# A change to a kernel

A Trainium2 kernel in Tile. Each change is traced through the code before it is run; then its result is given, and at the end why.

## The kernel

This version passes the check below. Parts that the changes do not touch are left out, as marked.

~~~python
from contextlib import ExitStack
import concourse.bass as bass
import concourse.tile as tile
from concourse import mybir
from concourse.masks import make_identity
from concourse._compat import with_exitstack
F32 = mybir.dt.float32
BF16 = mybir.dt.bfloat16
I32 = mybir.dt.int32
U32 = mybir.dt.uint32
AF = mybir.ActivationFunctionType
ALU = mybir.AluOpType
AX = mybir.AxisListType
PSUM = bass.MemoryType.PSUM
ENG = mybir.EngineType
P = 128
# ... lines 17 to 19 left out
def kernel_body(
    ctx: ExitStack,
    tc: tile.TileContext,
    x: bass.AP,
    ctx_in: bass.AP,
    g_xattn: bass.AP,
    g_ffn: bass.AP,
    ln_gamma: bass.AP,
    ln_beta: bass.AP,
    w_q: bass.AP,
    w_kv: bass.AP,
    w_out: bass.AP,
    b_out: bass.AP,
    gate: bass.AP,
    gate_w: bass.AP,
    gate_b: bass.AP,
    expert_w: bass.AP,
    expert_b: bass.AP,
    out: bass.AP,
):
    nc = tc.nc
    B, S, D = x.shape
    SK = ctx_in.shape[1]
    INNER = w_q.shape[1]
    DH = 64
    H = INNER // DH
    NPAIR = H // 2
    NC = D // P
    NE = expert_w.shape[0]
    NG = gate_w.shape[0]
    assert NPAIR * P == INNER and NPAIR == 8
    W2 = 2 * SK
    COLS = H * SK
    NKC = -(-(COLS + 1) // P)
    KLAST = COLS + 1 - (NKC - 1) * P
    PADC = NKC * P
    TPB = S // P
    NT = B * TPB
    T = NT * P
    SCALE = DH ** -0.5
    ROW = 528
    NRB = 9
# ... lines 62 to 68 stand in the diff
    oft = of.rearrange("(t p) d -> t p d", p=P)
    const = ctx.enter_context(tc.tile_pool(name="const", bufs=1))
# ... lines 71 to 77 stand in the diff
        return ps_m.tile([P, 512], F32, tag="mm", name=name)
    ident = const.tile([P, P], F32, name="ident")
    make_identity(nc, ident)
    eps_t = const.tile([P, 1], F32, name="eps_t")
    nc.gpsimd.memset(eps_t, EPS)
    eps2_t = const.tile([P, 1], F32, name="eps2_t")
    nc.gpsimd.memset(eps2_t, EPS * EPS)
    ones_b = const.tile([P, P], BF16, name="ones_b")
    nc.gpsimd.memset(ones_b, 1.0)
    upper = const.tile([P, P], BF16, name="upper")
    nc.gpsimd.memset(upper, 1.0)
    nc.gpsimd.affine_select(
        upper, upper, pattern=[[1, P]], compare_op=ALU.is_gt, fill=0.0,
        base=0, channel_multiplier=-1,
    )
    iota_e = const.tile([P, NG], F32, name="iota_e")
    nc.gpsimd.iota(iota_e, [[1, NG]], base=0, channel_multiplier=0, allow_small_or_imprecise_dtypes=True)
    rowoff = const.tile([1, 2 * NG], BF16, name="rowoff")
    nc.gpsimd.memset(rowoff, float(BIG))
    for k in range(2):
        for e in range(NE):
            nc.gpsimd.memset(rowoff[:, k * NG + e : k * NG + e + 1], float(e * CAP))
    tokid = const.tile([P, NT], I32, name="tokid")
    nc.gpsimd.iota(tokid, [[P, NT]], base=0, channel_multiplier=1)
    onehot = const.tile([P, P], F32, name="onehot")
    nc.gpsimd.memset(onehot, 0.0)
    nc.gpsimd.memset(onehot[0:1, KLAST - 1 : KLAST], 1.0)
    attns = []
    for n in range(2):
        a = const.tile([P, COLS + 1], F32, name=f"attn{n}")
        nc.gpsimd.memset(a[:, COLS:], 1.0)
        attns.append(a)
    rows = []
    for n in range(NRB):
# ... lines 112 to 125 stand in the diff
    gbias = const.tile([P, NG], F32, name="gbias")
    bout = const.tile([P, D], F32, name="bout")
    nc.gpsimd.memset(bout, 0.0)
    gwb = const.tile([P, NG, D], F32, name="gwb")
    nc.gpsimd.dma_start(gam, ln_gamma.rearrange("(c p) -> p c", p=P))
    nc.gpsimd.dma_start(bet, ln_beta.rearrange("(c p) -> p c", p=P))
    for n, g in enumerate((g_xattn, gate, g_ffn)):
        nc.gpsimd.dma_start(gates[:, n : n + 1], g.partition_broadcast(P))
    nc.gpsimd.dma_start(gbias, gate_b.partition_broadcast(P))
    nc.gpsimd.dma_start(bout[0:1, :], b_out.unsqueeze(0))
    tg = const.tile([P, 3], F32, name="tg")
    nc.scalar.activation(tg, gates, AF.Tanh)
    gx = const.tile([P, 1], F32, name="gx")
    nc.vector.tensor_mul(gx, tg[:, 0:1], tg[:, 1:2])
    gf = tg[:, 2:3]
    big = const.tile([P, NE * NC * D], F32, name="big")
    we = big.rearrange("p (e c d) -> p e c d", e=NE, c=NC)
    o = 0
    wqT = big[:, o : o + NPAIR * D].rearrange("p (j d) -> p j d", j=NPAIR)
    o += NPAIR * D
    wout = big[:, o : o + NPAIR * D].rearrange("p (j d) -> p j d", j=NPAIR)
    o += NPAIR * D
    kT = big[:, o : o + NPAIR * B * SK].rearrange("p (j k) -> p j k", j=NPAIR)
    o += NPAIR * B * SK
    vT = big[:, o : o + NPAIR * B * SK].rearrange("p (j k) -> p j k", j=NPAIR)
    o += NPAIR * B * SK
    assert o <= NE * NC * D
    m_sb = const.tile([P, NC, COLS], F32, name="m_sb")
    vw = const.tile([P, NKC, D], F32, name="vw")
    with tc.tile_pool(name="setup", bufs=1) as sp, tc.tile_pool(name="wstream", bufs=4) as wsp:
        cn = sp.tile([SK, B, D], F32, name="cn")
        nc.sync.dma_start(cn, ctx_in.rearrange("b k d -> k b d"))
        cT = sp.tile([P, NC, B * SK], F32, name="cT")
        for c in range(NC):
            ptr = tr_tile(f"ctr{c}")
            for b in range(B):
                nc.tensor.transpose(
                    ptr[:, b, :SK], cn[:, b, c * P : (c + 1) * P], ident[:SK, :SK]
                )
            nc.vector.tensor_copy(
                cT[:, c, :].rearrange("p (b k) -> p b k", b=B), ptr[:, :, :SK]
            )
        for s in range(INNER // P):
            w = wsp.tile([P, NC, 2 * P], F32, tag="ws", name=f"wkv{s}")
# ... lines 170 to 172 left out
            for half in range(2):
                j = 2 * s + half
                pk = mm_tile(f"pkv{j}")
                for c in range(NC):
                    nc.tensor.matmul(
                        pk[:, : B * SK],
                        w[:, c, half * P : (half + 1) * P],
                        cT[:, c, :],
                        start=(c == 0),
                        stop=(c == NC - 1),
                    )
                dst = kT[:, j, :] if j < NPAIR else vT[:, j - NPAIR, :]
                if half:
                    nc.vector.tensor_copy(dst, pk[:, : B * SK])
                else:
                    nc.scalar.copy(dst, pk[:, : B * SK])
        for c in range(NC):
            w = wsp.tile([P, INNER], F32, tag="ws", name=f"wq{c}")
            nc.sync.dma_start(w, w_q[c * P : (c + 1) * P, :])
            for g in range(NPAIR // 4):
                ptr = tr_tile(f"qtr{c}_{g}")
                for jj in range(4):
                    j = 4 * g + jj
                    nc.tensor.transpose(ptr[:, jj, :], w[:, j * P : (j + 1) * P], ident)
                nc.vector.tensor_copy(
                    wqT[:, 4 * g : 4 * g + 4, c * P : (c + 1) * P], ptr
                )
        nc.sync.dma_start(wout, w_out.rearrange("(j p) n -> p j n", p=P))
    work = ctx.enter_context(tc.tile_pool(name="work", bufs=2))
    small = ctx.enter_context(tc.tile_pool(name="small", bufs=3))
    def fill_blk(v, b, src):
        for hh in range(2):
            r = slice(hh * DH, (hh + 1) * DH)
            nc.gpsimd.tensor_copy(
                v[r, :, hh * SK : (hh + 1) * SK], src[r, :, b * SK : (b + 1) * SK]
            )
    def build_m(b):
        for j0, j1 in ((0, 3), (3, 6), (6, 8)):
            for c in range(NC):
                pm = mm_tile(f"pm{b}_{c}_{j0}")
                for j in range(j0, j1):
                    nc.tensor.matmul(
                        pm[:, (j - j0) * W2 : (j - j0 + 1) * W2],
                        wqT[:, j, c * P : (c + 1) * P],
                        kblk[:, j, :],
                        start=True,
                        stop=True,
                    )
                nc.scalar.copy(m_sb[:, c, j0 * W2 : j1 * W2], pm[:, : (j1 - j0) * W2])
    def build_vw(b):
        for k in range(NKC):
            js = [j for j in range(NPAIR) if j * W2 < (k + 1) * P and (j + 1) * W2 > k * P]
            last = k == NKC - 1
            pv = mm_tile(f"pv{b}_{k}")
            for n, j in enumerate(js):
                a = j * GAP + P + k * P - j * W2
                nc.tensor.matmul(
                    pv,
                    vblk[:, a : a + P],
                    wout[:, j, :],
                    start=(n == 0),
                    stop=(n == len(js) - 1 and not last),
                )
# ... lines 236 to 242 stand in the diff
        nc.gpsimd.memset(t, 1.0)
        e12.append(t)
    def stile(tag, i, n=1, dt=F32):
        return small.tile([P, n], dt, tag=tag, name=f"{tag}_{i}")
    def load_x(i):
        xt = work.tile([P, D], F32, tag="x", name=f"x_{i}", bufs=5)
        nc.sync.dma_start(xt, xf[i])
        xs[i] = xt
    def norm_stats(key, src):
        st = stile("st" + key[0], key, 6)
        nc.vector.bn_stats(st, src)
        mv = stile("mv" + key[0], key, 2)
        nc.vector.bn_aggr(mv, st)
        mvs[key] = mv
    def norm_root(key):
        twice, mv = key[0] == "a", mvs[key]
        sd = stile("sd" + key[0], key)
        nc.scalar.activation(
            sd,
            mv[:, 1:2],
            AF.Sqrt,
            bias=eps2_t if twice else eps_t,
            scale=1.0 + EPS if twice else 1.0,
        )
        sds[key] = sd
    def norm_shift(key):
        mv, sd = mvs.pop(key), sds.pop(key)
        rs = stile("rs" + key[0], key)
        nc.vector.reciprocal(rs, sd)
        nb = stile("nb" + key[0], key)
        nc.vector.scalar_tensor_tensor(nb, mv[:, 0:1], -1.0, rs, ALU.mult, ALU.mult)
        norms[key] = rs, nb
    def norm_apply(key, dst, src):
        rs, nb = norms.pop(key)
        nc.scalar.activation(dst, src, AF.Identity, bias=nb, scale=rs)
    def input_transpose(i):
        y = ys.pop(i)
        ptr = tr_tile(f"xtr{i}")
        for c in range(NC):
            nc.tensor.transpose(ptr[:, c, :], y[:, c * P : (c + 1) * P], ident)
        xnT = work.tile([P, NC, P], F32, tag="xnT", name=f"xnT_{i}", bufs=2)
        for c in range(NC):
            nc.scalar.activation(
                xnT[:, c, :],
                ptr[:, c, :],
                AF.Identity,
                bias=bet[:, c : c + 1],
                scale=gam[:, c : c + 1],
            )
        xnTs[i] = xnT
    def heads(t):
# ... lines 294 to 300 stand in the diff
                scs[i][:, n0:n1],
                xnTs[i][:, c, :],
                m_sb[:, c, n0:n1],
                start=(c == 0),
                stop=(c == NC - 1),
            )
    def softmax_exp(i):
        s, a = heads(scs.pop(i)), heads(attns[i % 2])
        xnTs.pop(i)
        mx, nm, sm = (stile(t, i, H) for t in ("mx", "nmx", "sm"))
        nc.vector.tensor_reduce(mx, s, AX.X, ALU.max)
        nc.vector.tensor_scalar(nm, mx, -SCALE, None, ALU.mult)
        for h in range(H):
            nc.scalar.activation(
                a[:, h, :],
                s[:, h, :],
                AF.Exp,
                bias=nm[:, h : h + 1],
                scale=SCALE,
                accum_out=sm[:, h : h + 1],
            )
        smxs[i] = sm
    def softmax_div(i):
        a = heads(attns[i % 2])
        ri = stile("ri", i, H)
        nc.vector.reciprocal(ri, smxs.pop(i))
        nc.vector.tensor_tensor(
            a, a, ri.unsqueeze(2).to_broadcast([P, H, SK]), ALU.mult
        )
    def attn_transpose(i, g):
        attn = attns[i % 2]
        k0 = 4 * g
        n = min(4, NKC - k0)
        ptr = tr_tile(f"atr{i}_{g}")
        aT = work.tile([P, 4, P], F32, tag="aT", name=f"aT_{i}_{g}", bufs=3)
        for k in range(k0, k0 + n):
            m = KLAST if k == NKC - 1 else P
            nc.tensor.transpose(ptr[:m, k - k0, :], attn[:, k * P : k * P + m], ident)
        full = n if k0 + n < NKC else n - 1
        nc.scalar.copy(aT[:, :full, :], ptr[:, :full, :])
        if full < n:
            nc.scalar.copy(aT[:KLAST, full, :], ptr[:KLAST, full, :])
        aTs[i, g] = aT
    def attend(i):
        po = mm_tile(f"po{i}")
        for k in range(NKC):
            m = KLAST if k == NKC - 1 else P
            nc.tensor.matmul(
                po,
                aTs[i, k // 4][:m, k % 4, :],
                vw[:m, k, :],
                start=(k == 0),
                stop=(k == NKC - 1),
# ... lines 354 to 360 stand in the diff
    def gate_logits(i, e0, e1):
        if e0 == 0:
            pgs[i] = stile("pg", i, NG)
        for e in range(e0, e1):
            prod = work.tile([P, D], F32, tag="prod", name=f"prod_{i}_{e}", bufs=1)
            nc.vector.tensor_tensor_reduce(
                prod,
                hrs[i][:, :D],
                gwb[:, e, :],
                1.0,
                gbias[:, e : e + 1],
                ALU.mult,
                ALU.add,
                pgs[i][:, e : e + 1],
            )
    csum = [small.tile([P, 2, NG], BF16, tag="cs", name="cs_init")]
    nc.vector.memset(csum[0], 0.0)
    counted = {}
    def choose(i):
        pg = pgs.pop(i)
        v8, i8 = stile("v8", i, 8), stile("i8", i, 8, U32)
        nc.vector.max(v8, pg)
        nc.vector.max_index(i8, v8, pg)
        msk = small.tile([P, 2, NG], BF16, tag="msk", name=f"msk_{i}")
        nc.vector.tensor_tensor(
            msk,
            iota_e.unsqueeze(1).to_broadcast([P, 2, NG]),
            i8[:, 0:2].unsqueeze(2).to_broadcast([P, 2, NG]),
            ALU.is_equal,
        )
        c1 = small.tile([P, 2, NG], BF16, tag="cs", name=f"cs_{i}")
        nc.vector.tensor_tensor(c1, csum[0], msk, ALU.add)
        nc.scalar.activation(
            e12[i % 3][:, 1:2], v8[:, 0:1], AF.Exp, bias=v8[:, 1:2], scale=-1.0
        )
        nc.gpsimd.tensor_copy(hrs[i][:, D + 2 : D + 3].bitcast(I32), tokid[:, i : i + 1])
        i8s[i], msks[i], counted[i] = i8, msk, csum[0]
        csum[0] = c1
    def weigh(i):
        w2, dn, rd = stile("w2", i, 2), stile("dn", i), stile("rd", i)
        nc.vector.scalar_tensor_tensor(
            w2, i8s.pop(i)[:, 0:2], float(NE), e12[i % 3], ALU.is_lt, ALU.mult
        )
# ... lines 404 to 412 stand in the diff
        nc.tensor.matmul(
            pp[:, : 2 * NG],
            ones_b,
            counted.pop(i).rearrange("p k e -> p (k e)"),
# ... lines 417 to 422 stand in the diff
        )
        dst = small.tile([P, 2], I32, tag="dst", name=f"dst_{i}")
        with nc.allow_low_precision("row numbers are whole and below 2^24"):
            nc.vector.tensor_reduce(dst, pos, AX.X, ALU.add)
        for k in range(2):
            ins = nc.gpsimd.indirect_dma_start(
                out=hb[k],
                out_offset=bass.IndirectOffsetOnAxis(ap=dst[:, k : k + 1], axis=0),
                in_=hr[:, :].bitcast(I32),
                in_offset=None,
                bounds_check=NROWS - 1,
                oob_is_err=False,
# ... lines 435 to 440 stand in the diff
    def step(i):
        if is_tile(i + 4):
            load_x(i + 4)
        if is_tile(i + 1):
            if (i + 1) % TPB == 0:
                build_m((i + 1) // TPB)
            scores(i + 1, 0)
        if is_tile(i + 2):
            input_transpose(i + 2)
        for g in range(3):
            if is_tile(i):
                attn_transpose(i, g)
            if is_tile(i + 1) and g < 2:
                scores(i + 1, g + 1)
        if is_tile(i + 1):
            softmax_exp(i + 1)
        if is_tile(i):
            attend(i)
        if (i + 1) % TPB == 0 and is_tile(i + 1):
            build_vw((i + 1) // TPB)
        if is_tile(i - 1):
            gate_logits(i - 1, EARLY, NG)
            choose(i - 1)
        if is_tile(i + 4):
            norm_stats(f"a{i + 4}", xs[i + 4])
        if is_tile(i + 3):
            ys[i + 3] = work.tile([P, D], F32, tag="y", name=f"y_{i + 3}", bufs=2)
            norm_apply(f"a{i + 3}", ys[i + 3], xs[i + 3])
        if is_tile(i + 4):
            norm_root(f"a{i + 4}")
        if is_tile(i + 1):
            softmax_div(i + 1)
        if is_tile(i):
            residual(i)
            norm_stats(f"h{i}", x1s[i])
            norm_root(f"h{i}")
        if is_tile(i + 4):
# ... lines 478 to 483 stand in the diff
            hrs[i] = rows[i % NRB]
            norm_apply(f"h{i}", hrs[i][:, :D], x1s.pop(i))
            gate_logits(i, 0, EARLY)
        if (i + 2) % TPB == TPB // 2 and i + 2 < NT - TPB:
# ... lines 488 to 592 stand in the diff
            in_=of,
            in_offset=bass.IndirectOffsetOnAxis(ap=tok, axis=0),
            bounds_check=T - 1,
            oob_is_err=False,
        )
# ... lines 598 to 648 stand in the diff
            out_offset=bass.IndirectOffsetOnAxis(ap=tok, axis=0),
            in_=acc,
            in_offset=None,
            bounds_check=T - 1,
            oob_is_err=False,
        )
# ... lines 655 to 726 stand in the diff
    'L0_ffn_gate_w', 'L0_ffn_gate_b', 'L0_ffn_expert_w', 'L0_ffn_expert_b',
]
_OUTS = [((4, 2048, 512), 'float32')]
def kernel(**inputs):
    import numpy as _np
    import concourse.bacc as _bacc
    import concourse.tile as _tile
    from concourse import mybir as _mybir
    from concourse.bass_utils import run_bass_kernel_spmd as _run
    nc = _bacc.Bacc("TRN2", target_bir_lowering=False, num_devices=1)
    arrays, args = {}, []
    for name in _INS:
        a = _np.ascontiguousarray(inputs[name])
        arrays[f"in_{name}_dram"] = a
        args.append(nc.dram_tensor(f"in_{name}_dram", a.shape, _mybir.dt.from_np(a.dtype), kind="ExternalInput").ap())
    for i, (shape, dtype) in enumerate(_OUTS):
        dt = _mybir.dt.from_np(_np.dtype(dtype))
        args.append(nc.dram_tensor(f"out_{i}_dram", shape, dt, kind="ExternalOutput").ap())
    with _tile.TileContext(nc) as tc:
        kernel_body(tc, *args)
    r = _run(nc, [arrays], core_ids=[0])
    got = tuple(r.results[0][f"out_{i}_dram"] for i in range(len(_OUTS)))
    return got[0]
~~~

## The check

Each version is built for the chip and then run in the instruction-level simulator with its race detector on. The run must end, and the outputs must be finite and agree with the reference within bounds. A version can fail by a data race, a semaphore race, a deadlock, NaN or inf, wrong values, a read of memory that it has not written, or a refusal by the build. The simulator fills memory that was never written with NaN and refuses most reads of bytes that still belong to an earlier tile. Tile gives a tile its slot at its first write; tiles of one tag take their slots in the order in which the code first writes them, while other ready work may be reordered; a deadlock over slots is found when the kernel is built.

## Change 1, to the kernel above

~~~diff
--- before.py
+++ after.py
@@ -62,7 +62,11 @@
     CAP = T
     NROWS = NE * CAP
     BIG = 4 * NROWS
-    NS = NT + NE
+    N1 = 16
+    NA = NT - N1
+    EVER = NT - 13
+    SNAP = NT - 5
+    MAGIC = 1.5 * 2.0**30
     GAP = W2 + P
     xf = x.flatten_outer_dims().rearrange("(t p) d -> t p d", p=P)
     of = out.flatten_outer_dims()
@@ -71,7 +75,7 @@
     ps_s = ctx.enter_context(tc.tile_pool(name="ps_s", bufs=1, space=PSUM))
     ps_t = ctx.enter_context(tc.tile_pool(name="ps_t", bufs=2, space=PSUM))
     ps_m = ctx.enter_context(tc.tile_pool(name="ps_m", bufs=3, space=PSUM))
-    hb = [tc.dram_tile([NROWS + 1, ROW], I32, name=f"hb{k}") for k in range(2)]
+    hb = [tc.dram_tile([NROWS + P, ROW], I32, name=f"hb{k}") for k in range(2)]
     def tr_tile(name):
         return ps_t.tile([P, 4, P], F32, tag="tr", name=name)
     def mm_tile(name):
@@ -112,14 +116,16 @@
         r = const.tile([P, ROW], F32, name=f"row{n}")
         nc.gpsimd.memset(r[:, D:], 0.0)
         rows.append(r)
-    nc.gpsimd.memset(rows[0][0:1, :D], 0.0)
-    nc.gpsimd.memset(rows[0][0:1, D + 2 : D + 3].bitcast(I32), BIG)
+    nc.gpsimd.memset(rows[0][:, :D], 0.0)
+    nc.gpsimd.memset(rows[0][:, D + 2 : D + 3].bitcast(I32), BIG)
     for k in range(2):
-        nc.gpsimd.dma_start(hb[k][NROWS : NROWS + 1, :], rows[0][0:1, :].bitcast(I32))
-    kblk = const.tile([P, NPAIR, W2], F32, name="kblk")
-    vblk = const.tile([P, NPAIR * GAP + P], F32, name="vblk")
-    for blk in (kblk, vblk):
-        nc.gpsimd.memset(blk, 0.0)
+        nc.gpsimd.dma_start(hb[k][NROWS:, :], rows[0][:, :].bitcast(I32))
+    blks = const.tile([P, NE * D], F32, name="blks")
+    assert NPAIR * (W2 + GAP) + P <= NE * D
+    nc.gpsimd.memset(blks, 0.0)
+    kblk = blks[:, : NPAIR * W2].rearrange("p (j k) -> p j k", j=NPAIR)
+    vblk = blks[:, NPAIR * W2 : NPAIR * (W2 + GAP) + P]
+    eb = blks[:, : NE * D].rearrange("p (e d) -> p e d", e=NE)
     gam = const.tile([P, NC], F32, name="gam")
     bet = const.tile([P, NC], F32, name="bet")
     gates = const.tile([P, 3], F32, name="gates")
@@ -236,7 +242,7 @@
             if last:
                 nc.tensor.matmul(pv, onehot, bout, start=False, stop=True)
             nc.scalar.copy(vw[:, k, :], pv)
-    xs, xnTs, ys, scs, aTs, pos_, x1s, hrs, mvs, sds, norms, pgs, i8s, v8s, msks, smxs = ({} for _ in range(16))
+    xs, xnTs, ys, scs, aTs, pos_, x1s, hrs, mvs, sds, norms, pgs, i8s, v8s, msks, smxs, pps = ({} for _ in range(17))
     e12 = []
     for n in range(3):
         t = const.tile([P, 2], F32, name=f"e12_{n}")
@@ -294,7 +300,7 @@
         return t[:, :COLS].rearrange("p (h k) -> p h k", k=SK)
     def scores(i, g):
         if g == 0:
-            scs[i] = ps_s.tile([P, COLS], F32, tag="sc", name=f"sc_{i}")
+            scs[i] = ps_s.tile([P, 3 * 512], F32, tag="sc", name=f"sc_{i}")
         n0, n1 = g * 512, min((g + 1) * 512, COLS)
         for c in range(NC):
             nc.tensor.matmul(
@@ -354,7 +360,7 @@
             )
         pos_[i] = po
     def residual(i):
-        x1 = work.tile([P, D], F32, tag="x1", name=f"x1_{i}", bufs=3)
+        x1 = work.tile([P, D], F32, tag="x1", name=f"x1_{i}", bufs=2)
         nc.vector.scalar_tensor_tensor(x1, pos_.pop(i), gx, xs.pop(i), ALU.mult, ALU.add)
         nc.sync.dma_start(oft[i], x1)
         x1s[i] = x1
@@ -404,9 +410,9 @@
         nc.vector.tensor_scalar(dn, w2[:, 0:1], w2[:, 1:2], TINY, ALU.add, ALU.max)
         nc.vector.reciprocal(rd, dn)
         nc.vector.tensor_scalar(hrs[i][:, D : D + 2], w2, rd, gf, ALU.mult, ALU.mult)
-    def dispatch(i):
-        msk, hr = msks.pop(i), hrs.pop(i)
-        pp = mm_tile(f"pp{i}")
+    def place(i):
+        msk = msks[i]
+        pps[i] = pp = mm_tile(f"pp{i}")
         m2 = msk.rearrange("p k e -> p (k e)")
         nc.tensor.matmul(pp[:, : 2 * NG], upper, m2, start=True, stop=False)
         nc.tensor.matmul(pp[:, : 2 * NG], ones_b[0:1, :], rowoff, start=False, stop=False)
@@ -417,6 +423,8 @@
             start=False,
             stop=True,
         )
+    def dispatch(i):
+        msk, hr, pp = msks.pop(i), hrs.pop(i), pps.pop(i)
         pos = small.tile([P, 2, NG], F32, tag="pos", name=f"pos_{i}")
         nc.vector.tensor_tensor(
             pos, pp[:, : 2 * NG].rearrange("p (k e) -> p k e", k=2), msk, ALU.mult
@@ -435,6 +443,9 @@
             )
             tc.declare_no_dep(ins.ins, group="scatter", reason="rows of one bucket differ")
             tc.add_to_no_dep_group("scatter", ins.ins)
+            if i > SNAP:
+                tc.declare_no_dep(ins.ins, group="block", reason="blocks full by tile SNAP")
+                tc.add_to_no_dep_group(f"late{i}", ins.ins)
     EARLY = 5
     def is_tile(i):
         return 0 <= i < NT
@@ -478,6 +489,7 @@
             norm_shift(f"a{i + 4}")
         if is_tile(i - 1):
             weigh(i - 1)
+            place(i - 1)
             dispatch(i - 1)
         if is_tile(i):
             norm_shift(f"h{i}")
@@ -488,105 +500,156 @@
             fill_blk(kblk, (i + 2) // TPB + 1, kT)
             fill_blk(gapped[:, :, P:], (i + 2) // TPB + 1, vT)
         if i == NT - TPB + 1:
+            nc.sync.dma_start(eb, expert_b.partition_broadcast(P))
             for e in range(NE):
                 nc.sync.dma_start(we[:, e], expert_w[e].rearrange("(c p) n -> p c n", p=P))
     gapped = vblk[:, : NPAIR * GAP].rearrange("p (j g) -> p j g", j=NPAIR)
     fill_blk(kblk, 0, kT)
     fill_blk(gapped[:, :, P:], 0, vT)
-    with tc.manual_schedule():
-        for i in range(-4, NT + 1):
-            step(i)
-            if i == -4:
-                nc.sync.dma_start(gwb, gate_w.partition_broadcast(P))
-    pc = mm_tile("pc")
-    nc.tensor.matmul(
-        pc[:, : 2 * NG], ones_b, csum[0].rearrange("p k e -> p (k e)"), start=True, stop=True
-    )
     ph = ctx.enter_context(tc.tile_pool(name="ph2", bufs=1))
-    eb = m_sb.rearrange("p c n -> p (c n)")[:, : NE * D].rearrange("p (e d) -> p e d", e=NE)
-    nc.sync.dma_start(eb, expert_b.partition_broadcast(P))
-    cnt = ph.tile([P, 2, NE], F32, name="cnt")
-    nc.vector.tensor_copy(
-        cnt, pc[:, : 2 * NG].rearrange("p (k e) -> p k e", k=2)[:, :, :NE]
-    )
-    it = ph.tile([P, NS], F32, name="it")
-    nc.gpsimd.iota(it, [[1, NS]], base=0, channel_multiplier=0, allow_small_or_imprecise_dtypes=True)
-    i128 = ph.tile([P, NT], F32, name="i128")
-    nc.gpsimd.iota(i128, [[P, NT]], base=0, channel_multiplier=0, allow_small_or_imprecise_dtypes=True)
+    it128 = ph.tile([P, NT], F32, name="it128")
+    nc.gpsimd.iota(it128, [[P, NT]], base=0, channel_multiplier=0, allow_small_or_imprecise_dtypes=True)
     iota_p = ph.tile([P, 1], F32, name="iota_p")
     nc.gpsimd.iota(iota_p, [[0, 1]], base=0, channel_multiplier=1, allow_small_or_imprecise_dtypes=True)
-    o = NE * NT
-    cmp = vblk[:, :o].rearrange("p (e t) -> p e t", e=NE)
-    nt = ph.tile([P, 2, NE], F32, name="nt")
-    send = ph.tile([P, 2, NE], F32, name="send")
-    for k in range(2):
+    ecap = ph.tile([P, NE], F32, name="ecap")
+    nc.gpsimd.iota(ecap, [[CAP, NE]], base=-NROWS, channel_multiplier=0, allow_small_or_imprecise_dtypes=True)
+    tri = ph.tile([P, NE, NE], F32, name="tri")
+    nc.gpsimd.memset(tri, 0.0)
+    for e in range(NE):
+        nc.gpsimd.memset(tri[:, e, : e + 1], 1.0)
+    drow = ph.tile([P, 3, NE], F32, name="drow")
+    nc.gpsimd.memset(drow, float(BIG))
+    early = ph.tile([P, NE + 1], F32, name="early")
+    nc.gpsimd.memset(early, 0.0)
+    base = ph.tile([P, NE], F32, name="base")
+    dbase = ph.tile([P, NE - 1], F32, name="dbase")
+    cnt = ph.tile([P, 2, NE], F32, name="cnt")
+    full = ph.tile([P, 3, NE], F32, name="full")
+    rem = ph.tile([P, NE], F32, name="rem")
+    ends = ph.tile([P, 3, NE], F32, name="ends")
+    prow = ph.tile([P, 2, NE], F32, name="prow")
+    sums = ph.tile([P, NE, NE], F32, name="sums")
+    pidx = ph.tile([P, 2, NE], I32, name="pidx")
+    nrow = ph.tile([P, 2], I32, name="nrow")
+    sizes = (N1, NA, NT)
+    starts = [ph.tile([P, n], I32, name=f"starts{t}") for t, n in enumerate(sizes)]
+    which = [ph.tile([P, n], I32, name=f"which{t}") for t, n in enumerate(sizes)]
+    m_flat = m_sb.rearrange("p c n -> p (c n)")
+    hTs = [
+        m_flat[:, n * D : (n + 1) * D].rearrange("p (c k) -> p c k", k=P) for n in range(6)
+    ]
+    scr = m_flat[:, 6 * D :]
+    assert NT * (2 * NE + 1) <= NC * COLS - 6 * D
+    def count_rows(cs):
+        pc = mm_tile("pc")
+        nc.tensor.matmul(
+            pc[:, : 2 * NG], ones_b, cs.rearrange("p k e -> p (k e)"), start=True, stop=True
+        )
+        return pc[:, : 2 * NG].rearrange("p (k e) -> p k e", k=2)[:, :, :NE]
+    def whole(dst, src):
+        nc.vector.tensor_scalar(dst, src, -(P - 1) / 2.0, MAGIC, ALU.add, ALU.add)
+        nc.vector.tensor_scalar(dst, dst, -MAGIC, None, ALU.add)
+    def running(dst, v):
         nc.vector.tensor_tensor(
-            cmp,
-            cnt[:, k, :].unsqueeze(2).to_broadcast([P, NE, NT]),
-            i128.unsqueeze(1).to_broadcast([P, NE, NT]),
-            ALU.is_gt,
-        )
-        nc.vector.tensor_reduce(nt[:, k, :], cmp, AX.X, ALU.add)
-    nc.vector.tensor_copy(send, nt)
-    for e in range(1, NE):
+            sums, v.unsqueeze(1).to_broadcast([P, NE, NE]), tri, ALU.mult
+        )
+        nc.vector.tensor_reduce(dst, sums, AX.X, ALU.add)
+    def fill_table(t, first, room):
+        n = sizes[t]
+        ge, gm = (
+            room[:, m * n * NE : (m + 1) * n * NE].rearrange("p (s e) -> p s e", e=NE)
+            for m in range(2)
+        )
+        f = room[:, 2 * n * NE : 2 * n * NE + n]
         nc.vector.tensor_tensor(
-            send[:, :, e : e + 1], send[:, :, e : e + 1], send[:, :, e - 1 : e], ALU.add
-        )
-    end = ph.tile([P, 2, NE + 1], F32, name="end")
-    nc.vector.memset(end[:, :, NE:], 0.0)
-    nc.vector.tensor_tensor(end[:, :, :NE], send, nt, ALU.subtract)
-    nc.vector.scalar_tensor_tensor(
-        end[:, :, :NE], end[:, :, :NE], float(P), cnt, ALU.mult, ALU.add
-    )
-    dend = ph.tile([P, 2, NE], F32, name="dend")
-    nc.vector.tensor_tensor(dend, end[:, :, 1:], end[:, :, :NE], ALU.subtract)
-    drow = ph.tile([P, 2, NE], F32, name="drow")
-    nc.vector.tensor_scalar(drow, nt, -float(P), float(CAP), ALU.mult, ALU.add)
-    idx2 = ph.tile([P, 2, NS], I32, name="idx2")
-    ei = ph.tile([P, 2, NS], I32, name="ei")
-    ge = vblk[:, o : o + NS * NE].rearrange("p (s e) -> p s e", e=NE)
-    o += NS * NE
-    gm = vblk[:, o : o + NS * NE].rearrange("p (s e) -> p s e", e=NE)
-    o += NS * NE
-    f1, f2, f3 = (vblk[:, o + n * NS : o + (n + 1) * NS] for n in range(3))
-    def per_tile(v):
-        return v.unsqueeze(1).to_broadcast([P, NS, NE])
-    for k in range(2):
+            ge,
+            it128[:, :n].unsqueeze(2).to_broadcast([P, n, NE]),
+            ends[:, t, :].unsqueeze(1).to_broadcast([P, n, NE]),
+            ALU.is_ge,
+        )
         nc.vector.tensor_tensor(
-            ge, it.unsqueeze(2).to_broadcast([P, NS, NE]), per_tile(send[:, k, :]), ALU.is_ge
-        )
-        nc.vector.tensor_reduce(f1, ge, AX.X, ALU.add)
-        nc.vector.tensor_scalar(ei[:, k, :], f1, float(NE - 1), None, ALU.min)
-        nc.vector.tensor_tensor(gm, ge, per_tile(drow[:, k, :]), ALU.mult)
-        nc.vector.tensor_reduce(f2, gm, AX.X, ALU.add)
-        nc.vector.scalar_tensor_tensor(f2, it, float(P), f2, ALU.mult, ALU.add)
-        nc.vector.tensor_scalar(f2, f2, iota_p, -float(NROWS), ALU.add, ALU.add)
-        nc.vector.tensor_tensor(gm, ge, per_tile(dend[:, k, :]), ALU.mult)
-        nc.vector.tensor_reduce(f3, gm, AX.X, ALU.add)
-        nc.vector.scalar_tensor_tensor(f3, it, -float(P), f3, ALU.mult, ALU.add)
-        nc.vector.tensor_scalar(f3, f3, end[:, k, 0:1], None, ALU.add)
-        nc.vector.scalar_tensor_tensor(f2, f3, iota_p, f2, ALU.is_gt, ALU.mult)
-        nc.vector.tensor_scalar(idx2[:, k, :], f2, float(NROWS), None, ALU.add)
-    slots = [(k, s) for k in range(2) for s in range(NS)]
-    hss, toks, accs, hsTs, turn = {}, {}, {}, {}, [0, 0]
+            gm, ge, drow[:, t, :].unsqueeze(1).to_broadcast([P, n, NE]), ALU.mult
+        )
+        nc.vector.tensor_reduce(f, gm, AX.X, ALU.add)
+        nc.vector.scalar_tensor_tensor(f, f, first, it128[:, :n], ALU.add, ALU.add)
+        nc.vector.tensor_scalar(starts[t], f, float(NROWS), None, ALU.min)
+        nc.vector.tensor_reduce(f, ge, AX.X, ALU.add)
+        nc.vector.tensor_scalar(which[t], f, float(NE - 1), None, ALU.min)
+    def early_table():
+        running(ends[:, 0, :], full[:, 0, :])
+        nc.vector.tensor_scalar(
+            drow[:, 0, : NE - 1], full[:, 0, : NE - 1], -1.0, float(CAP), ALU.mult, ALU.add
+        )
+        fill_table(0, 0.0, work.tile([P, D], F32, tag="prod", name="scr1", bufs=1))
+        nc.vector.tensor_scalar(early[:, 1:], ends[:, 0, :], float(N1 * P), None, ALU.min)
+        nc.vector.tensor_tensor(base, early[:, 1:], early[:, :NE], ALU.subtract)
+        nc.vector.tensor_tensor(dbase, base[:, 1:], base[:, : NE - 1], ALU.subtract)
+        nc.vector.tensor_scalar(dbase, dbase, float(CAP), None, ALU.add)
+    def first_table(pc):
+        nc.vector.tensor_copy(cnt, pc)
+        whole(full[:, 1, :], cnt[:, 0, :])
+        nc.vector.tensor_tensor(rem, full[:, 1, :], base, ALU.subtract)
+        running(ends[:, 1, :], rem)
+        nc.vector.tensor_tensor(drow[:, 1, : NE - 1], dbase, rem[:, : NE - 1], ALU.subtract)
+        fill_table(1, base[:, 0:1], scr)
+    def second_table():
+        whole(full[:, 2, :], cnt[:, 1, :])
+        running(ends[:, 2, :], full[:, 2, :])
+        nc.vector.tensor_scalar(
+            drow[:, 2, : NE - 1], full[:, 2, : NE - 1], -1.0, float(CAP), ALU.mult, ALU.add
+        )
+        fill_table(2, 0.0, scr)
+        for k in range(2):
+            nc.vector.tensor_copy(nrow[:, k : k + 1], ends[:, k + 1, NE - 1 :])
+    def part_table():
+        f = full[:, 1:, :]
+        nc.vector.tensor_scalar(prow, f, iota_p, None, ALU.add)
+        nc.vector.tensor_tensor(cnt, prow, cnt, ALU.is_lt)
+        nc.vector.tensor_tensor(
+            prow, prow, ecap.unsqueeze(1).to_broadcast([P, 2, NE]), ALU.add
+        )
+        nc.vector.tensor_tensor(prow, prow, cnt, ALU.mult)
+        nc.vector.tensor_scalar(pidx, prow, float(NROWS), None, ALU.add)
+    ring = rows[(NT % NRB) :] + [
+        attns[a][:, v * ROW : (v + 1) * ROW] for a in range(2) for v in range(2)
+    ]
+    assert NT % NRB == 1
+    ring += [rows[0]]
+    px = []
+    hss, toks, accs, hsTs, exps, pes, turn = {}, {}, {}, {}, {}, {}, [0, 0]
     def slot_load(n):
-        k, s = slots[n]
-        hs = rows[turn[0] % NRB]
+        k, t, s = order[n]
+        hs = ring[turn[0] % len(ring)]
         turn[0] += 1
-        nc.gpsimd.indirect_dma_start(
-            out=hs[:, :].bitcast(I32),
-            out_offset=None,
-            in_=hb[k],
-            in_offset=bass.IndirectOffsetOnAxis(ap=idx2[:, k, s : s + 1], axis=0),
-            bounds_check=NROWS,
-            oob_is_err=True,
-        )
+        if t is None:
+            nc.gpsimd.indirect_dma_start(
+                out=hs[:, :].bitcast(I32),
+                out_offset=None,
+                in_=hb[k],
+                in_offset=bass.IndirectOffsetOnAxis(ap=pidx[:, k, s : s + 1], axis=0),
+                bounds_check=NROWS + P - 1,
+                oob_is_err=True,
+            )
+        else:
+            r = nc.values_load(
+                starts[t][0:1, s : s + 1],
+                engines=[ENG.SP],
+                min_val=0,
+                max_val=NROWS,
+                skip_runtime_bounds_check_because="the table clamps it",
+            )
+            ins = nc.sync.dma_start(hs[:, :].bitcast(I32), hb[k][bass.ds(r, P), :])
+            if t == 0:
+                for i in range(SNAP + 1, NT):
+                    if hs is not rows[i % NRB]:
+                        tc.declare_no_dep(ins.ins, group=f"late{i}", reason="blocks full by tile SNAP")
+                tc.add_to_no_dep_group("block", ins.ins)
         hss[n] = hs
-    def slot_acc(n, tag="x", bufs=5):
-        k, s = slots[n]
+    def slot_acc(n):
+        k = order[n][0]
         tok = hss[n][:, D + 2 : D + 3].bitcast(I32)
         toks[n] = tok
-        acc = work.tile([P, D], F32, tag=tag, name=f"acc_{n}", bufs=bufs)
+        acc = work.tile([P, D], F32, tag="x", name=f"acc_{n}", bufs=5)
         ins = nc.gpsimd.indirect_dma_start(
             out=acc,
             out_offset=None,
@@ -598,51 +661,48 @@
         tc.declare_no_dep(ins.ins, group=f"sc{k}", reason="tokens of one pass differ")
         tc.add_to_no_dep_group(f"ga{k}", ins.ins)
         accs[n] = acc
-    hT4 = [
-        attns[n // 2][:, n % 2 * D : (n % 2 + 1) * D].rearrange("p (c k) -> p c k", k=P)
-        for n in range(4)
-    ]
-    def slot_tr(n, rare=False):
+    def slot_tr(n):
         hs = hss[n]
         ptr = tr_tile(f"str{n}")
         for c in range(NC):
             nc.tensor.transpose(ptr[:, c, :], hs[:, c * P : (c + 1) * P], ident)
-        if rare:
-            hsT = work.tile([P, NC, P], F32, tag="aT", name=f"hsT_{n}", bufs=3)
-        else:
-            hsT = hT4[turn[1] % 4]
-            turn[1] += 1
+        hsT = hTs[turn[1] % len(hTs)]
+        turn[1] += 1
         nc.scalar.copy(hsT, ptr)
         hsTs[n] = hsT
-    def slot_mm(n):
-        k, s = slots[n]
-        e = nc.values_load(
-            ei[0:1, k, s : s + 1],
-            engines=[ENG.PE, ENG.DVE],
-            min_val=0,
-            max_val=NE - 1,
-            skip_runtime_bounds_check_because="the table clamps it",
-        )
+    def slot_pe(n):
+        k, t, s = order[n]
+        if t is None:
+            e = s
+            w = we[:, e]
+        else:
+            e = nc.values_load(
+                which[t][0:1, s : s + 1],
+                engines=[ENG.PE, ENG.DVE],
+                min_val=0,
+                max_val=NE - 1,
+                skip_runtime_bounds_check_because="the table clamps it",
+            )
+            w = we[:, bass.ds(e, 1)].rearrange("p e c d -> p (e c) d")
         hsT = hsTs.pop(n)
-        pe = mm_tile(f"pe{n}")
+        if n % 2:
+            pe = mm_tile(f"pe{n}")
+        else:
+            pe = px[0][:, n // 2 % 3 * 512 : (n // 2 % 3 + 1) * 512]
         for c in range(NC):
-            nc.tensor.matmul(
-                pe,
-                hsT[:, c, :],
-                we[:, bass.ds(e, 1), c, :].rearrange("p e d -> p (e d)"),
-                start=(c == 0),
-                stop=(c == NC - 1),
-            )
-        hs, acc = hss.pop(n), accs[n]
-        t = work.tile([P, D], F32, tag="y", name=f"yb_{n}", bufs=2)
-        nc.vector.tensor_tensor(
-            t, pe, eb[:, bass.ds(e, 1), :].rearrange("p e d -> p (e d)"), ALU.add
-        )
+            nc.tensor.matmul(pe, hsT[:, c, :], w[:, c, :], start=(c == 0), stop=(c == NC - 1))
+        exps[n], pes[n] = e, pe
+    def slot_out(n):
+        k, t, s = order[n]
+        e, pe, hs, acc = exps.pop(n), pes.pop(n), hss.pop(n), accs[n]
+        b = eb[:, e] if t is None else eb[:, bass.ds(e, 1), :].rearrange("p e d -> p (e d)")
+        tt = work.tile([P, D], F32, tag="y", name=f"yb_{n}", bufs=2)
+        nc.vector.tensor_tensor(tt, pe, b, ALU.add)
         nc.vector.scalar_tensor_tensor(
-            acc, t, hs[:, D + k : D + k + 1], acc, ALU.mult, ALU.add
+            acc, tt, hs[:, D + k : D + k + 1], acc, ALU.mult, ALU.add
         )
     def slot_put(n):
-        k, s = slots[n]
+        k = order[n][0]
         acc, tok = accs.pop(n), toks.pop(n)
         ins = nc.gpsimd.indirect_dma_start(
             out=of,
@@ -655,72 +715,97 @@
         tc.declare_no_dep(ins.ins, group=f"sc{k}", reason="tokens of one pass differ")
         tc.declare_no_dep(ins.ins, group=f"ga{k}", reason="tokens of one pass differ")
         tc.add_to_no_dep_group(f"sc{k}", ins.ins)
-    ALWAYS = NS - 16
-    nsum = ph.tile([P, 2], I32, name="nsum")
-    nc.vector.tensor_copy(nsum, send[:, :, NE - 1])
-    count = [
-        nc.values_load(
-            nsum[0:1, k : k + 1],
+    order = [(0, 0, s) for s in range(N1)]
+    order += [(0, 1, s) for s in range(EVER - N1)]
+    order += [(0, None, e) for e in range(NE)]
+    half = len(order)
+    order += [(1, 2, s) for s in range(EVER)]
+    order += [(1, None, e) for e in range(NE)]
+    M = len(order)
+    others = [(0, 1, s) for s in range(EVER - N1, NA)]
+    others += [(1, 2, s) for s in range(EVER, NT)]
+    order += others
+    def rest(k):
+        count = nc.values_load(
+            nrow[0:1, k : k + 1],
             min_val=0,
-            max_val=NS,
-            skip_runtime_bounds_check_because="a count of tiles",
-        )
-        for k in range(2)
-    ]
-    order, block = [], {}
-    for k in range(2):
-        for s in range(ALWAYS + 4):
-            if s >= ALWAYS and s % 2 == ALWAYS % 2:
-                block[len(order)] = (count[k], s)
-            order.append(k * NS + s)
-    M = len(order)
-    half = M // 2
-    inside = {p + d for p in block for d in range(2)}
-    def rest(k):
-        with tc.If(count[k] > ALWAYS + 4):
-            for s in range(ALWAYS + 4, NS, 2):
-                if s > ALWAYS + 4:
-                    turn[0] -= 2
-                ns = [k * NS + s, k * NS + s + 1]
-                for n in ns:
+            max_val=T,
+            skip_runtime_bounds_check_because="a count of rows",
+        )
+        with tc.If(count > (EVER - (0 if k else N1)) * P):
+            for n in range(M, len(order)):
+                if order[n][0] == k:
+                    for part in (slot_load, slot_acc, slot_tr, slot_pe, slot_out, slot_put):
+                        part(n)
+    def tail(q):
+        i = NT - 1
+        if q < 3:
+            gate_logits(i, 3 * q, 3 * q + 3 if q < 2 else NG)
+        elif q == 3:
+            choose(i)
+        elif q == 5:
+            place(i)
+            pc = count_rows(csum[0])
+            weigh(i)
+            dispatch(i)
+            first_table(pc)
+        elif q == 7:
+            second_table()
+        elif q == 8:
+            part_table()
+    with tc.manual_schedule():
+        for i in range(-4, NT - 1):
+            if i == SNAP + 2:
+                whole(full[:, 0, :], count_rows(csum[0])[:, 0, :])
+            if i == NT - 2:
+                for n in range(5):
                     slot_load(n)
-                for n in ns:
-                    slot_acc(n, "x1", 3)
-                for n in ns:
-                    slot_tr(n, True)
-                for n in ns:
-                    slot_mm(n)
-                for n in ns:
-                    slot_put(n)
-    with tc.manual_schedule():
-        for q in range(-5, M + 1):
-            if q == half:
-                rest(0)
+            step(i)
+            if i == -4:
+                nc.sync.dma_start(gwb, gate_w.partition_broadcast(P))
+            if i == SNAP + 2:
+                early_table()
+        i = NT - 1
+        px.append(ps_s.tile([P, 3 * 512], F32, tag="sc", name="px"))
+        attn_transpose(i, 0)
+        attn_transpose(i, 1)
+        slot_tr(0)
+        slot_tr(1)
+        slot_load(5)
+        slot_pe(0)
+        attn_transpose(i, 2)
+        attend(i)
+        gate_logits(i - 1, EARLY, NG)
+        choose(i - 1)
+        weigh(i - 1)
+        place(i - 1)
+        dispatch(i - 1)
+        residual(i)
+        norm_stats(f"h{i}", x1s[i])
+        norm_root(f"h{i}")
+        norm_shift(f"h{i}")
+        hrs[i] = rows[i % NRB]
+        norm_apply(f"h{i}", hrs[i][:, :D], x1s.pop(i))
+        slot_tr(2)
+        for n in range(3):
+            slot_acc(n)
+        tail(0)
+        slot_out(0)
+        for q in range(1, M + 1):
             if q + 5 < M:
-                slot_load(order[q + 5])
-            if 0 <= q - 1 and q - 1 not in inside:
-                slot_put(order[q - 1])
-            for p in range(max(q, 0), min(q + 3, M)):
-                if q == max(p - 2, half if p >= half else -2):
-                    slot_acc(order[p])
-            if 0 <= q + 2 < M and q + 2 not in inside and q not in inside:
-                slot_tr(order[q + 2])
-            if q in block:
-                for p in range(q + 2, min(q + 4, M)):
-                    if p not in inside:
-                        slot_tr(order[p])
-                r, s = block[q]
-                pair = order[q : q + 2]
-                with tc.If(r > s):
-                    for n in pair:
-                        slot_tr(n, True)
-                    for n in pair:
-                        slot_mm(n)
-                    for n in pair:
-                        slot_put(n)
-            elif 0 <= q < M and q not in inside:
-                slot_mm(order[q])
-        rest(1)
+                slot_load(q + 5)
+            slot_put(q - 1)
+            for p in range(q, min(q + 3, M)):
+                if q == max(p - 2, half if p >= half else 0):
+                    slot_acc(p)
+            if q + 2 < M:
+                slot_tr(q + 2)
+            if q < M:
+                slot_pe(q)
+                slot_out(q)
+            tail(q)
+        for k in range(2):
+            rest(k)
 _INS = [
     'x', 'ctx_1024', 'g_xattn', 'g_ffn', 'L0_xattn_ln_gamma', 'L0_xattn_ln_beta',
     'L0_xattn_w_q', 'L0_xattn_w_kv', 'L0_xattn_w_out', 'L0_xattn_b_out', 'L0_xattn_gate',
~~~

### Trace

**Step 1. Inventory, in diff order.**
- Constants: `NS` goes; `N1`, `NA`, `EVER`, `SNAP`, `MAGIC` arrive.
- `hb[k]` grows from NROWS+1 to NROWS+P rows; all partitions of `rows[0]` now seed the dummy rows.
- `kblk`, `vblk` and `eb` become views of one tile, `blks`.
- The `sc` PSUM tile is widened to 3*512; `x1` drops to 2 bufs.
- `dispatch` is split into `place` and `dispatch`; scatters after SNAP get no-dep groups "block" and `late{i}`.
- `expert_b` is loaded at i == NT-TPB+1.
- New `ph2` tables, with `whole`, `running`, `fill_table` and the three table builders plus `part_table`.
- Full blocks load by direct DMA on SP at a register row; partial blocks load by indirect DMA. The ring is rows plus attns quarters.
- `hTs` and scratch sit in `m_sb`; even slots accumulate in `px`.
- `rest` moves to the end; the last attention tile is interleaved with the first slots.

**Step 2. Constants.** The output (4, 2048, 512) gives D=512, NC=4, TPB=16, NT=64, T=8192. So N1=16, NA=48, EVER=51, SNAP=59, and NT % NRB = 64 % 9 = 1, which satisfies `assert NT % NRB == 1`. SK and NE are not printed; the build asserts bind them. With SK=77 and NE=8 as a plausible case, COLS=1232 and NKC=10. Then `NPAIR * (W2 + GAP) + P` is 8*436+128=3616 against 4096, and the scratch assert is 64*17=1088 against 4928-3072=1856. Both hold there.

**Step 3. Does `whole` round down to a multiple of 128?** MAGIC = 1.5*2^30 lies where the fp32 spacing is 128. For src = 128m+r, src-63.5 lies within 63.5 of 128m, so adding MAGIC rounds to 128m exactly; r=0 and r=127 both work. VectorE computes in fp32, as the Trainium skill's VectorE page states. Counts are bf16 per partition, at most 64, hence exact; the matmul sums in fp32.

**Step 4. Tables.** `tri[:, e, : e+1] = 1` makes `running` an inclusive prefix sum. In table 0, past expert 0, the start is CAP + (128s - full0): right. Past all experts the last `drow` column, left at BIG, drives the sum above NROWS, and `ALU.min` with NROWS clamps to the dummy block. In table 1 the start past expert 0 is base0 + 128s + (base1-base0+CAP) - rem0 = CAP + base1 + (128s-rem0): right. `base` comes from the clipped cumulative `early`, so table 1 resumes exactly where table 0 stopped. For partials, a valid lane keeps full+p+e*CAP; an invalid one gives NROWS. The bound `NROWS + P - 1` and r <= NROWS with P rows both fit NROWS+P.

**Step 5. Is the snapshot the one claimed?** Before step(61), the last `choose` was choose(59) in step(60), so csum covers tiles 0..59. `early_table` runs after step(61), and the first loads come before step(62). dispatch(59) was issued in step(60). A block full by tile 59 has no later row, because positions in a bucket only grow. Late scatters 60..63 therefore miss those bytes, and the dummy block is above their bound NROWS-1.

**Step 6. Do the exemptions drop a needed edge?** Loads 0..4 go to rows[1..5], held by tiles 55..59, whose scatters are not in any late group. Load 5 writes rows[6] (tile 60), 6 writes rows[7] (61), 7 writes rows[8] (62). In each, `if hs is not rows[i % NRB]` keeps that tile's edge. Load 12 writes rows[0] at q=7, after dispatch(63) at q=5; 63 % 9 = 0, so its edge also stays. A late scatter ignores earlier block loads, but hr for 60..63 is rows[6], [7], [8], [0], none block-loaded before its scatter. How the tracker keeps all scatters 0..59 as writers past 60 and 61 is not printed; this is a residual risk.

**Step 7. Attention data reused as slots.** Loads 8..11 write attns quarters, 1056 of 1233 columns. attns[0] was last read for tile 62, in step(62); attns[1] in attn_transpose(63), traced before q=5. hTs overwrite `m_sb`, last read by scores(63, 2) in step(62). These accesses carry no exemption, so tracked order closes them.

**Step 8. eb over kblk and vblk.** The last build_m and build_vw run at i=47 (batch 3); `eb` loads at i=49. The last fill has i+2=40. No fill follows, and the write-after-read is tracked.

**Step 9. PSUM.** sc takes 3 banks, tr 2, mm 3: eight. `px` takes the single sc slot after sc_63, whose last readers are in softmax_exp(63). Each even slot uses one whole bank, n//2%3, and each accumulation starts with start=True. At tail(5), pe5 has been consumed; pp63 and pc occupy two of three mm slots. In the epilogue po63 and pp62 live together, and PE has no further mm need before residual. No slot cycle appears.

**Step 10. The tail loop.** Before q=1: load 0..5, tr 0..2, acc 0..2, pe and out 0. At q=1: load 6, put 0, acc 3, tr 3, pe 1. In the middle, half=16+35+8=59: at q=59, accs 59, 60 and 61 follow put(58). At q=M=118 only put(117) runs. Load 16 (first of table 1) is at q=11, after first_table at q=5; table 2 is ready at q=7 and pidx at q=8, before slot 51 first needs it.

**Step 11. Does the last tile get everything?** gate_logits(62, 5, NG), choose, weigh, place and dispatch run in the epilogue. Tile 63 gets logits in thirds at q=0..2, choose at 3, dispatch at 5. residual(63) precedes slot_acc(0), so every gather from `of` follows all `oft` stores. `rest(0)` now runs after pass 1; its gather ignores only sc0, so edges to sc1 remain and the sum is unaffected by order. The thresholds (51-16)*128 and 51*128 match the row units of `nrow`.

**Step 12. Unwritten accumulator rows?** Dummy lanes have tok BIG, so the gather skips them and acc holds old contents; the put skips the same lanes, and the weights are zero from the seeded row. Only full or masked rows of hb are read, so no unwritten DRAM is touched.

**Step 13. Space.** In the plausible case, blks grows 1920 bytes over the old pair, x1 returns 2048, and ph2 grows from about 2176 to 2528: net about +224 bytes. A total from the printed tiles with NG=9 is near 210.2 thousand bytes, against about 208 KiB. The unprinted shapes stop an exact sum, but the growth is small.

**Step 14. Operands.** The SP direct DMA is a plain HWDGE copy without cast, 128 partitions. `whole` and `first_table` read one PSUM input on VectorE. No new GpSimd operation touches PSUM, and the new reductions write F32.

**Step 15. Weighing.** No certain fault was found. The riskiest new access is the early block load racing late scatters, closed by the SNAP count and by `if hs is not rows[i % NRB]`. Remaining risks are the tracker's handling of the groups and the tight SBUF. The forecast is a pass.

Verdict before the run: it passes the check (chance of passing: 77 in 100).

### Result

The version passed the check. It also gave the right result on a Trainium2 chip.

## Why change 1 passed

A near version failed with a data race:

~~~text
RaceCondition: Single-core race (core 0)
WRITE(row6_126) without proper synchronization with prior op READ(row6_126) that updates DMASW1_49 to 272, but this WRITE only waited on DMASW1_49 >= 256. Both are SDMA packets (numbered per (queue, engine) ring, over the whole run, in the order their producers registered them): prior is packets on SWDGE queue 0 (qPoolDynamic) engines 0,1,2,3,4,5,6,7,8,9,10,11,12,13,14,15 (#129 on engine 0); current is packets on HWDGE queue of SP (qSPDynamicHW) engines 0,1,2,3,4,5,6,7,8,9,10,11,12,13,14,15 (#156 on engine 0): different DMA queues, and nothing but a waited semaphore orders packets across queue [cut]
[cut]
~~~

From that version to this one:

~~~diff
--- before.py
+++ after.py
@@ -446,5 +446,5 @@
             if i > SNAP:
                 tc.declare_no_dep(ins.ins, group="block", reason="blocks full by tile SNAP")
-                tc.add_to_no_dep_group("late", ins.ins)
+                tc.add_to_no_dep_group(f"late{i}", ins.ins)
     EARLY = 5
     def is_tile(i):
@@ -641,5 +641,7 @@
             ins = nc.sync.dma_start(hs[:, :].bitcast(I32), hb[k][bass.ds(r, P), :])
             if t == 0:
-                tc.declare_no_dep(ins.ins, group="late", reason="blocks full by tile SNAP")
+                for i in range(SNAP + 1, NT):
+                    if hs is not rows[i % NRB]:
+                        tc.declare_no_dep(ins.ins, group=f"late{i}", reason="blocks full by tile SNAP")
                 tc.add_to_no_dep_group("block", ins.ins)
         hss[n] = hs
@@ -738,7 +740,7 @@
     def tail(q):
         i = NT - 1
-        if q in (1, 2, 3):
-            gate_logits(i, 3 * q - 3, 3 * q if q < 3 else NG)
-        elif q == 4:
+        if q < 3:
+            gate_logits(i, 3 * q, 3 * q + 3 if q < 2 else NG)
+        elif q == 3:
             choose(i)
         elif q == 5:
@@ -764,6 +766,4 @@
             if i == SNAP + 2:
                 early_table()
-        for n in range(3):
-            slot_acc(n)
         i = NT - 1
         px.append(ps_s.tile([P, 3 * 512], F32, tag="sc", name="px"))
@@ -778,5 +778,4 @@
         gate_logits(i - 1, EARLY, NG)
         choose(i - 1)
-        slot_out(0)
         weigh(i - 1)
         place(i - 1)
@@ -789,4 +788,8 @@
         norm_apply(f"h{i}", hrs[i][:, :D], x1s.pop(i))
         slot_tr(2)
+        for n in range(3):
+            slot_acc(n)
+        tail(0)
+        slot_out(0)
         for q in range(1, M + 1):
             if q + 5 < M:
~~~

The easiest place to break was the early full-block load, because two different buffers share one exemption. Waiving order on `hb` is sound: a block that is full by tile `SNAP` gains no later rows, so the scatters of tiles 60 to 63 miss it.

The same load also writes an SBUF row tile. Load 5 takes `ring[5]`, which is `rows[6]`, and 60 % 9 = 6, so the scatter of tile 60 still reads that row as its source. The near version put all late scatters in one group, `"late"`, and exempted the load from all of them. That dropped the row's write-after-read edge along with the `hb` edge.

Its message fits. An SP write to `row6_126` waited for `DMASW1_49 >= 256`, while the earlier qPoolDynamic read brings that semaphore to 272, one DMA of 16 further. The pair is load 5 and a scatter of tile 60: of the exempted loads 0 to 15 only load 5 writes `rows[6]`, and of the late scatters only those of tile 60 read it.

Here `late{i}` with `if hs is not rows[i % NRB]` keeps that edge for rows 6, 7, 8 and 0. The message states the rule, that only a waited semaphore orders packets across queues. The Trainium skill's DMA page also makes the completion semaphore the only ordering between DMAs.

The trace in hindsight. The forecast was right. Step 6 decided it: loads 5, 6, 7 and 12 land on rows[6], rows[7], rows[8] and rows[0], the sources of tiles 60, 61, 62 and 63, and the guard keeps each edge. The near run failed on `row6_126`, which bears this out.

One sentence of step 7 is too strong: loads 8 to 11 have t == 0, so they do carry the exemption against the late scatters. Its conclusion holds, because those scatters do not touch `attns` and the attention accesses are in no late group. The other steps stand. The recount agrees on SNAP=59, EVER=51, half=59, M=118 and the ph2 sums 2176 and 2528.

Steps 2, 7, 10 and 13 rest partly on the guess SK=77, NE=8, and step 13's total also on NG=9. The pass settles step 6's doubt about the dependency tracker for this run, and step 13's doubt about space.

To carry over. When a DMA is exempted from ordering against a group because their DRAM rows differ, list every other buffer the pair shares. Compare the load's SBUF destination with each exempted scatter's source, ring slot by ring slot.
